# A change to a kernel

A Trainium2 kernel in Tile. Each change is traced through the code before it is run; then its result is given, and at the end why.

## The inputs

From the reference program:

~~~python
kernel_name = 'mk_adj_preln_d2_adj_128_7e5ce6'
_drawn_inputs = setup_inputs
def setup_inputs(seed: int = 0):
    np.random.seed(seed)
    _w = jnp.asarray
    def _rec_inputs():
        import jax
        import jax.numpy as jnp
        _gk = jax.random.key(seed)
        x = -0.000929 + 1 * jax.random.normal(jax.random.fold_in(_gk, 1), (3327, 128), jnp.float32)
        _w = (1.0 + jnp.arange(3327, dtype=jnp.float32)) ** -0.5
        _w = _w / _w.mean()
        _pij = jnp.clip(0.00120228 * _w[:, None] * _w[None, :], 0.0, 1.0)
        _a = jax.random.uniform(jax.random.fold_in(_gk, 2), (3327, 3327)) < _pij
        _a = jnp.logical_or(_a, jnp.eye(3327, dtype=bool))
        _af = _a.astype(jnp.float32)
        _af = _af * jax.random.uniform(jax.random.fold_in(_gk, 3), (3327, 3327), jnp.float32, 0.05, 1)
        adj = _af
        return x, adj
    x, adj = _rec_inputs()
    def _L0_gnn_setup():
        import jax, jax.numpy as jnp
        import numpy as np
        N = 8192
        F = 128
        key = jax.random.key(seed)
        k1, k2, k3 = jax.random.split(key, 3)
        x = jax.random.normal(k1, (N, F), dtype=jnp.float32)
        adj = jax.random.uniform(k2, (N, N), dtype=jnp.float32)
        limit = float(np.sqrt(6.0 / (F + F)))
        weight = jax.random.uniform(k3, (F, F), dtype=jnp.float32, minval=-limit, maxval=limit)
        return {'x': x, 'adj': adj, 'weight': weight}
    _L0_gnn_all = _L0_gnn_setup()
    _L0_gnn_in = {k: v for k, v in _L0_gnn_all.items() if k in ('weight', )}
    del _L0_gnn_all
    def _L1_gnn_setup():
        import jax, jax.numpy as jnp
        import numpy as np
        N = 1024
        D = 128
        H = 8
        key = jax.random.key(seed)
        ks = jax.random.split(key, 7)
        s = (D * H) ** (-0.5)
        return {'x': jax.random.normal(ks[0], (N, D), dtype=jnp.float32), 'spatial_encoding': jax.random.normal(ks[1], (N, N), dtype=jnp.float32), 'edge_encoding': jax.random.normal(ks[2], (N, N), dtype=jnp.float32), 'Wq': jax.random.normal(ks[3], (D * H, D), dtype=jnp.float32) * s, 'Wk': jax.random.normal(ks[4], (D * H, D), dtype=jnp.float32) * s, 'Wv': jax.random.normal(ks[5], (D * H, D), dtype=jnp.float32) * s, 'Wo': jax.random.normal(ks[6], (D, D * H), dtype=jnp.float32) * s}
    _L1_gnn_all = _L1_gnn_setup()
    _L1_gnn_in = {k: v for k, v in _L1_gnn_all.items() if k in ('Wq', 'Wk', 'Wv', 'Wo', )}
    del _L1_gnn_all
    return {
        "x": x,
        "adj": adj,
        "L0_gnn_weight": _L0_gnn_in["weight"],
        "L1_gnn_Wq": _L1_gnn_in["Wq"],
        "L1_gnn_Wk": _L1_gnn_in["Wk"],
        "L1_gnn_Wv": _L1_gnn_in["Wv"],
        "L1_gnn_Wo": _L1_gnn_in["Wo"],
    }
def setup_inputs(seed=0):
    import zlib
    import numpy as np
    out = dict(_drawn_inputs(seed))
    spreads = {}
    factors = {'L1_gnn_Wq': 8.0, 'L1_gnn_Wk': 8.0, 'L1_gnn_Wv': 6.345, 'L1_gnn_Wo': 8.0}
    for name, (base, spread) in spreads.items():
        noise = np.random.default_rng([zlib.crc32(name.encode()), seed]).standard_normal(out[name].shape)
        drawn = base * np.exp(spread * noise) if base else spread * noise
        out[name] = jnp.asarray(drawn.astype(out[name].dtype))
    for name, factor in factors.items():
        out[name] = (out[name] * factor).astype(out[name].dtype)
    return out
~~~

## The kernel

This version passes the check below. Parts that the changes do not touch are left out, as marked.

~~~python
from contextlib import ExitStack
from functools import partial
import concourse.bass as bass
import concourse.tile as tile
from concourse import mybir
from concourse._compat import with_exitstack
from concourse.masks import make_identity
F32 = mybir.dt.float32
F32R = mybir.dt.float32r
U32 = mybir.dt.uint32
AF = mybir.ActivationFunctionType
ALU = mybir.AluOpType
AX = mybir.AxisListType
PSUM = bass.MemoryType.PSUM
DRAM = bass.MemoryType.DRAM
P = 128
N = 3327
D = 128
H = 8
E = D * H
NT = (N + P - 1) // P
MJ = NT
W = 512
CHUNKS = [*((i * W, W) for i in range(5)), (5 * W, 384), (5 * W + 384, 383)]
MP = MJ * P
JH = MJ // 2
KQ = MP // 8
QUARTERS = [0, 3, 6, 9, JH]
GH = 8
C = 16
U = 16
LATE = 6
SEGMENTS = [0, *(4 * k * k for k in range(2, 29)), N]
WIDER = [*SEGMENTS[:-1:2], N]
NS = len(SEGMENTS) - 1
SLOTS = [135, 27, *[20] * 4, *[15] * 6, *[13] * (NT - 12)]
FIRST_SLOT = [sum(SLOTS[:t]) for t in range(NT + 1)]
MODERATE = 20.0
NO_EDGE = -1.0e30
X = H + 2
R = 32
LOWEST = -3.0e38
LN_EPS = 1e-5
DEG_EPS = 1e-8
class Later:
    def __init__(self):
        self.now, self.steps, self.n = 0, [], 0
    def __call__(self, tiles, step):
        self.n += 1
        self.steps.append((self.now + tiles, self.n, step))
    def run(self, upto):
        while found := sorted(x for x in self.steps if x[0] <= upto):
            self.steps.remove(found[0])
            found[0][2]()
    def tile_done(self):
        self.run(self.now)
        self.now += 1
    def rest(self):
        self.run(float("inf"))
def rows_of(t: int) -> int:
    return min(P, N - t * P)
@with_exitstack
def kernel_body(
    ctx: ExitStack,
    tc: tile.TileContext,
# ... lines 66 to 74 left out
):
    nc = tc.nc
    const = ctx.enter_context(tc.tile_pool(name="const", bufs=1))
    dram = ctx.enter_context(tc.tile_pool(name="dram", bufs=1, space=DRAM))
    ident = const.tile([P, P], F32, name="ident")
    make_identity(nc, ident)
    eps = const.tile([P, 1], F32, name="eps")
    nc.gpsimd.memset(eps, LN_EPS)
    q_d = dram.tile([D, N * H], F32, name="q_d")
    k_d = dram.tile([D, N * H], F32, name="k_d")
    v_d = dram.tile([D + 4, N * H], F32, name="v_d")
    o_d = dram.tile([D, N, H], F32, name="o_d")
    x1_d = dram.tile([N, D], F32, name="x1_d")
    qt_d = dram.tile([(D + 3) * C, MP], F32, name="qt_d")
    kt_d = dram.tile([(D + 3) * C, MP], F32, name="kt_d")
    zeros_d = dram.tile([2, W], F32, name="zeros_d")
    kn_d = dram.tile([N, E], F32, name="kn_d")
    vn_d = dram.tile([N, E + P], F32, name="vn_d")
    edges_d = dram.tile([N, D + 3, X], F32, name="edges_d")
    few = const.tile([1, 1], mybir.dt.int32, name="few")
    edge_adj = const.tile([P, FIRST_SLOT[-1]], F32, name="edge_adj")
    edge_col = const.tile([P, FIRST_SLOT[-1]], mybir.dt.int32, name="edge_col")
    nc.vector.memset(edge_adj, 0.0)
    def layernorm_relu(pool, h, xt, r):
        stats = pool.tile([P, nc.vector.BN_STATS_DIM], F32, tag="ln_stats", name="ln_stats")
        nc.vector.bn_stats(stats[:r], xt)
        mv = pool.tile([P, nc.vector.BN_AGGR_DIM], F32, tag="ln_mv", name="ln_mv")
        nc.vector.bn_aggr(mv[:r], stats[:r])
        rstd = pool.tile([P, 1], F32, tag="ln_rstd", name="ln_rstd")
        nc.scalar.activation(rstd[:r], mv[:r, 1:2], AF.Sqrt, bias=eps[:r])
        nc.vector.reciprocal(rstd[:r], rstd[:r])
        shift = pool.tile([P, 1], F32, tag="ln_shift", name="ln_shift")
# ... lines 107 to 110 left out
    def find_edges(pool, t, a, r, unfit, whole, wider, places):
# ... lines 112 to 115 left out
        value = pool.tile([P, rounds, ns, 8], F32, tag=f"value{n}", name="value")
        at = pool.tile([P, rounds, ns, 8], U32, tag=f"at{n}", name="at")
# ... lines 118 to 129 left out
        column = pool.tile([P, n], F32, tag=f"column{n}", name="column")
# ... lines 131 to 135 left out
        missed = pool.tile([P, 2], F32, tag="missed", name="missed")
# ... lines 137 to 142 left out
        top = pool.tile([P, 8 * turns], F32, tag=f"top{turns}", name="top")
        top_at = pool.tile([P, 8 * turns], U32, tag=f"top_at{turns}", name="top_at")
# ... lines 145 to 155 left out
        place = pool.tile([P, 8 * turns], F32, tag=f"place{turns}", name="place")
        nc.vector.tensor_copy(place[:r], top_at[:r])
        of = pool.tile([P, 8 * turns], F32, tag=f"of{turns}", name="of")
        if r < P:
            nc.vector.memset(of, 0.0)
        hit = pool.tile([P, 2 * NS * 8], F32, tag="hit", name="hit")
# ... lines 162 to 166 left out
        none = pool.tile([P, 8 * turns], F32, tag=f"none{turns}", name="none")
# ... lines 168 to 174 left out
    with (
        tc.tile_pool(name="l0", bufs=1) as l0,
        tc.tile_pool(name="small", bufs=4) as small,
    ):
        dis = l0.tile([P, NT], F32, name="dis")
        unfit = l0.tile([P, 3, NT], F32, name="unfit")
        nc.vector.memset(unfit, 0.0)
        minus_moderate = l0.tile([P, 1], F32, name="minus_moderate")
        nc.vector.memset(minus_moderate, -MODERATE)
        whole = l0.tile([P, 2 * NS * 8], F32, name="whole")
        for k in range(2 * NS):
            nc.gpsimd.memset(whole[:, 8 * k : 8 * k + 8], float(SEGMENTS[k % NS]))
        wider = l0.tile([P, (len(WIDER) - 1) * 8], F32, name="wider")
        for k in range(len(WIDER) - 1):
            nc.gpsimd.memset(wider[:, 8 * k : 8 * k + 8], float(WIDER[k]))
        places_i = l0.tile([P, 2 * NS * 8], mybir.dt.int32, name="places_i")
        nc.gpsimd.iota(places_i, [[1, 2 * NS * 8]], base=0, channel_multiplier=0)
        places = l0.tile([P, 2 * NS * 8], F32, name="places")
        nc.vector.tensor_copy(places, places_i)
        hs = l0.tile([P, NT, D], F32, name="hs")
        x_sb = l0.tile([P, NT, D], F32, name="x_sb")
        w0_sb = l0.tile([D, D], F32, name="w0_sb")
        nc.scalar.dma_start(out=w0_sb, in_=w0)
        wqkv = l0.tile([D, 3, E], F32, name="wqkv")
# ... lines 199 to 205 left out
        with (
            tc.tile_pool(name="adj_rows", bufs=4) as adj_rows,
            tc.tile_pool(name="junk", bufs=1) as junk,
            tc.tile_pool(name="found", bufs=2) as found,
        ):
            for t in range(NT):
                r = rows_of(t)
                a = adj_rows.tile([P, N], F32, tag="a", name="a")
                nc.sync.dma_start(out=a[:r], in_=adj[t * P : t * P + r, :])
                deg = small.tile([P, 1], F32, tag="deg", name="deg")
                by = junk.tile([P, N], F32, tag="by", name="by")
# ... lines 217 to 230 left out
                h = small.tile([P, D], F32, tag="h", name="h")
                layernorm_relu(small, h[:r], x_sb[:r, t, :], r)
                nc.vector.tensor_scalar_mul(hs[:r, t, :], h[:r], dis[:r, t : t + 1])
        with (
            tc.tile_pool(name="adj_cols", bufs=2) as adj_cols,
            tc.tile_pool(name="work", bufs=2) as work,
            tc.tile_pool(name="ps_agg", bufs=2, space=PSUM) as ps_agg,
            tc.tile_pool(name="ps_z", bufs=2, space=PSUM) as ps_z,
            tc.tile_pool(name="ps_tr", bufs=2, space=PSUM) as ps_tr,
            tc.tile_pool(name="ps_qkv", bufs=2, space=PSUM) as ps_qkv,
        ):
            ps = ps_tr.tile([D, P], F32, tag="tr", name="tr_unfit")
            peak = small.tile([P, 1], F32, tag="deg", name="peak")
# ... lines 244 to 247 left out
            for n0 in range(0, N, W):
                w = min(W, N - n0)
                at = adj_cols.tile([P, NT, W], F32, tag="at", name="at")
# ... lines 251 to 260 left out
                agg = ps_agg.tile([D, W], F32, tag="agg", name="agg")
# ... lines 262 to 275 left out
                agg_sb = work.tile([D, W], F32, tag="agg_sb", name="agg_sb")
                nc.vector.tensor_copy(agg_sb[:, :w], agg[:, :w])
                for c0 in range(0, w, P):
                    t = (n0 + c0) // P
                    r = rows_of(t)
                    z = ps_z.tile([P, D], F32, tag="z", name="z")
# ... lines 282 to 284 left out
                    y = work.tile([P, D], F32, tag="y", name="y")
                    nc.scalar.activation(y[:r], z[:r], AF.Relu, scale=dis[:r, t : t + 1])
                    x1 = work.tile([P, D], F32, tag="x1", name="x1")
                    nc.vector.tensor_add(x1[:r], y[:r], x_sb[:r, t, :])
                    nc.scalar.dma_start(out=x1_d[t * P : t * P + r, :], in_=x1[:r])
                    h = work.tile([P, D], F32, tag="h1", name="h1")
                    layernorm_relu(small, h[:r], x1[:r], r)
                    tr = ps_tr.tile([D, P], F32, tag="tr", name="tr")
                    nc.tensor.transpose(tr[:, :r], h[:r], ident[:r, :r])
                    ht = work.tile([D, P], F32, tag="ht", name="ht")
                    nc.scalar.copy(ht[:, :r], tr[:, :r])
                    qkv = work.tile([P, 3, E], F32, tag="qkv", name="qkv")
                    for i, dst in enumerate((q_d, k_d, v_d)):
                        for e0 in range(0, E, 512):
                            ps = ps_qkv.tile([P, 512], F32, tag="ps", name="ps")
# ... lines 300 to 313 left out
                        )
    def load_heads(eng, nat, src, d, n):
        by_row = src.rearrange("s (m h) -> s m h", h=H)[d : d + n, :, :]
        first = by_row[:, : (P - 1) * MJ, :].rearrange("s (p j) h -> p s j h", j=MJ)
# ... lines 318 to 321 left out
        rest = by_row[:, 112 * MJ :, :]
# ... lines 323 to 330 left out
    with (
        tc.tile_pool(name="prep", bufs=2) as prep,
        tc.tile_pool(name="ps_prep", bufs=6, space=PSUM) as ps_prep,
    ):
        none = prep.tile([P, MP], F32, tag="none", name="none")
# ... lines 336 to 343 left out
        for g in range(D // GH):
            for which, src, dst in (("q", q_d, qt_d), ("k", k_d, kt_d)):
                nat = prep.tile([P, GH, MJ, H], F32, tag="nat", name="nat")
                nc.gpsimd.memset(nat[96:P, :, MJ - 1, :], 0.0)
                load_heads(nc.sync, nat, src, g * GH, GH)
                pad = prep.tile([P, MJ, GH, C], F32R, tag="pad", name="pad")
# ... lines 350 to 354 left out
                heads_t = prep.tile([P, MP], F32R, tag="heads_t", name="heads_t")
# ... lines 356 to 360 left out
                for c in range(2):
                    for j0 in range(0, JH, 4):
                        nj = min(4, JH - j0)
                        ps = ps_prep.tile([P, 4, P], F32, tag="ps", name="ps")
# ... lines 365 to 383 left out
    def over_edges():
        with (
            tc.tile_pool(name="ps_turn", bufs=2, space=PSUM) as ps_turn,
            tc.tile_pool(name="ps_sum", bufs=1, space=PSUM) as ps_sum,
            ExitStack() as pools,
        ):
            def turned(by_head, src, n0, w, out, order):
                xs = by_head.tile([P, w * H], F32, tag=f"xs{w}", name="xs")
                nc.sync.dma_start(out=xs, in_=src[:D, n0 * H : (n0 + w) * H])
                xs = xs.rearrange("d (n h) -> d h n", h=H)
                for i in range((w + P - 1) // P):
                    r = min(P, w - i * P)
                    ps = ps_turn.tile([P, H, P], F32, tag="ps", name="ps_turn")
                    for h in range(H):
                        nc.tensor.transpose(ps[:r, h, :], xs[:, h, i * P : i * P + r], ident)
                    to = out(i).rearrange(f"p ({order}) -> p h d", h=H)
                    nc.scalar.copy(to[:r, : H // 2], ps[:r, : H // 2])
                    nc.vector.tensor_copy(to[:r, H // 2 :], ps[:r, H // 2 :])
            with (
                tc.tile_pool(name="by_head", bufs=2) as by_head,
                tc.tile_pool(name="by_node", bufs=6) as by_node,
            ):
                for src, dst, more in ((k_d, kn_d, 0), (v_d, vn_d, P)):
                    for n0 in range(0, N, W):
                        w = min(W, N - n0)
                        rows = []
                        def row(i):
                            rows.append(
                                by_node.tile([P, E + more], F32, tag=f"row{more}", name="row")
                            )
                            if more:
                                nc.gpsimd.memset(rows[-1][:, E:], 1.0)
                            return rows[-1][:, :E]
# ... lines 417 to 422 left out
            gathered = pools.enter_context(tc.tile_pool(name="gathered", bufs=1))
            first = pools.enter_context(tc.tile_pool(name="first", bufs=1))
            edge = pools.enter_context(tc.tile_pool(name="edge", bufs=2))
            kgs = [gathered.tile([P, E], F32, name=f"kg{b}") for b in range(4)]
            vgs = [gathered.tile([P, E + P], F32, name=f"vg{b}") for b in range(4)]
# ... lines 428 to 430 left out
            for t in range(NT):
                r, slots, s0 = rows_of(t), SLOTS[t], FIRST_SLOT[t]
                a = edge_adj[:, s0 : s0 + slots]
                factor = edge.tile([P, SLOTS[0]], F32, tag="factor", name="factor")
                bias = edge.tile([P, SLOTS[0]], F32, tag="bias", name="bias")
# ... lines 436 to 443 left out
                qn = edge.tile([P, E], F32, tag="qn", name="qn")
# ... lines 445 to 448 left out
                scores = pool.tile(
                    [P, SLOTS[0] if t == 0 else SLOTS[1], D], F32,
                    tag=f"scores{t == 0}", name="scores",
                )
                def gather(buffers, table, s):
                    to = buffers[turn % len(buffers)]
                    nc.gpsimd.indirect_dma_start(
                        to, None, table[:, :],
                        bass.IndirectOffsetOnAxis(
                            edge_col[:, s0 + s : s0 + s + 1].bitcast(U32), 0
                        ),
                        bounds_check=N - 1, oob_is_err=False,
                    )
                    return to
                for s in range(slots):
                    kg = gather(kgs, kn_d, s)
                    turn += 1
                    product = edge.tile([P, E], F32, tag="product", name="product")
# ... lines 467 to 474 left out
                found = edge.tile([P, D + 3, X], F32, tag="found", name="found")
                nc.gpsimd.memset(found[:, D:], 0.0)
                most = edge.tile([P, D], F32, tag="most", name="most")
# ... lines 478 to 488 left out
                sums = ps_sum.tile([P, 3, 512], F32, tag="sums", name="sums")
                for s in range(slots):
                    vg = gather(vgs, vn_d, s)
                    turn += 1
                    part = edge.tile([P, E + P], F32, tag="part", name="part")
# ... lines 494 to 500 left out
                    for b in range(3):
                        nc.tensor.matmul(
                            sums[:, b, : 3 * P], ident, part[:, b * 3 * P : (b + 1) * 3 * P],
                            start=(s == 0), stop=(s == slots - 1),
                        )
                for b in range(3):
                    nc.scalar.copy(
                        found[:, :D, 1 + 3 * b : 4 + 3 * b].rearrange("p d x -> p x d"),
                        sums[:, b, : 3 * P].rearrange("p (x d) -> p x d", d=D),
# ... lines 510 to 514 left out
    def attention(turn, sparse):
        with (
            tc.tile_pool(name="fixed", bufs=1) as fixed,
            tc.tile_pool(name="weights", bufs=14) as weights,
            tc.tile_pool(name="small", bufs=2) as small,
            tc.tile_pool(name="ps_s", bufs=2, space=PSUM) as ps_s,
            tc.tile_pool(name="ps_t", bufs=3, space=PSUM) as ps_t,
            tc.tile_pool(name="ps_o", bufs=1, space=PSUM) as ps_o,
        ):
            if not sparse:
                adj_r = [fixed.tile([P, MP], F32, name=f"adj_r{i}") for i in range(4)]
                adj_k = fixed.tile([P, 2, JH, W], F32, name="adj_k")
                sink = fixed.tile([P, 2, 512], F32, name="sink")
                for i in range(4):
                    nc.gpsimd.memset(adj_r[i][:, N:], LOWEST)
            qs = [fixed.tile([P, W], F32R, name=f"q{b}") for b in range(4)]
            ks = [fixed.tile([P, MP // 2], F32R, name=f"k{b}") for b in range(4)]
            nats = [fixed.tile([P, 2, JH, H], F32, name=f"nat{b}") for b in range(4)]
            vs = [fixed.tile([P, 2, JH, R], F32, name=f"v{b}") for b in range(2)]
            hopes = [fixed.tile([P, 4, X], F32, name=f"hope{b}") for b in range(8)]
            parts = 5 if sparse else 9
            tops = [fixed.tile([P, 4, parts], F32, name=f"top{b}") for b in range(4)]
            negs = [fixed.tile([P, 4], F32, name=f"neg{b}") for b in range(4)]
            halves = fixed.tile([P, 4, 2], F32R, name="halves")
            nc.vector.memset(halves.bitcast(F32), 0.0)
            for b in range(4):
                nc.vector.memset(qs[b].bitcast(F32), 0.0)
                nc.vector.memset(ks[b].bitcast(F32), 0.0)
                for c in range(2):
                    lo = 64 * c + 2 * C
                    nc.vector.memset(ks[b].bitcast(F32)[lo : lo + 2, :], 1.0)
            for b in range(2):
                nc.gpsimd.memset(vs[b], 0.0)
                nc.gpsimd.memset(vs[b][:, :, :, H : H + 1], 1.0)
            for b in range(4):
                nc.vector.memset(tops[b], LOWEST)
                nc.vector.memset(negs[b], 0.0)
            for b in range(8):
                nc.vector.memset(hopes[b], 0.0)
            def load(d, b, n0, w):
                q = qt_d[bass.ds(d * C, C), n0 : n0 + w]
                k = kt_d[bass.ds(d * C, C), :]
                v = v_d[bass.ds(d, 2), :].rearrange("s x -> (s x)")
                to_q, to_k = qs[b % 4].bitcast(F32), ks[b % 4].bitcast(F32)
                if sparse:
                    for i in range(0, (w + P - 1) // P, 1 if w % P else w // P):
                        r = min(P, w - i * P)
                        n = 1 if w % P else w // P
                        nc.sync.dma_start(
                            out=hopes[b][:r, i : i + n, :],
                            in_=edges_d[
                                n0 + i * P : n0 + (i + n - 1) * P + r, bass.ds(d, 1), :
                            ].rearrange("(i p) o x -> p (i o) x", i=n),
                        )
                for c in range(2):
                    lo, keys = 64 * c, slice(c * MP // 2, (c + 1) * MP // 2)
                    for at, rows in (
                        (0, q), (C, q[H:]), (C + H, q[:H]), (2 * C, zeros_d[:, :w]),
                    ):
                        at += lo
                        nc.sync.dma_start(out=to_q[at : at + rows.shape[0], :w], in_=rows)
                    for at in (lo, lo + C):
                        nc.sync.dma_start(out=to_k[at : at + C, :], in_=k[:, keys])
                    nc.sync.dma_start(
                        out=nats[b % 4][:, c].rearrange("p j h -> p (j h)"),
                        in_=v[c * MP // 2 * H : (c + 1) * MP // 2 * H].rearrange(
                            "(p x) -> p x", p=P
                        ),
                    )
            later = Later()
            def maxima(b, w):
                subs = [(i, min(P, w - i * P)) for i in range((w + P - 1) // P)]
                top, neg, q_to, k_by = tops[b % 4], negs[b % 4], qs[b % 4], ks[b % 4]
                def quarter(i, r, g, behind=1):
                    ps = ps_s.tile([P, 2, 512], F32, tag="ps", name="ps")
                    if sparse:
                        keys = slice(g * KQ, (g + 1) * KQ)
                    else:
                        keys = slice(QUARTERS[g] * P, QUARTERS[g + 1] * P)
                    n = keys.stop - keys.start
                    for c in (1 - behind, behind):
                        rows = slice(64 * c, 64 * c + 64)
                        nc.tensor.matmul(
                            ps[:r, c, :n],
                            q_to[rows, i * P : i * P + r],
                            k_by[rows, keys],
                            start=True, stop=True,
                        )
                    if sparse:
                        if i == 0 and g == 0:
                            nc.gpsimd.tensor_copy(top[:, :, 4], hopes[b][:, :, 0])
                        nc.vector.tensor_reduce(
                            top[:r, i, g : g + 1], ps[:r, :, :n], AX.XY, ALU.max
                        )
                    else:
                        for c in range(2):
                            nc.vector.tensor_tensor_reduce(
                                out=sink[:r, c, :n].rearrange("p (j k) -> p j k", k=P),
                                in0=ps[:r, c, :n].rearrange("p (j k) -> p j k", k=P),
                                in1=adj_r[i][:r].rearrange(
                                    "p (c k j) -> p c j k", c=2, j=JH
                                )[:, c, QUARTERS[g] : QUARTERS[g + 1]],
                                op0=ALU.add,
                                op1=ALU.max,
                                scale=1.0,
                                scalar=LOWEST,
                                accum_out=top[:r, i, 5 * c + g : 5 * c + g + 1],
                            )
                    if g == 3:
                        nc.vector.tensor_reduce(
                            neg[:r, i : i + 1], top[:r, i], AX.X, ALU.max, negate=True
                        )
                def halve():
                    upper, lower = halves[:, :, 0], halves[:, :, 1]
                    nc.gpsimd.tensor_copy(upper, neg)
                    nc.gpsimd.tensor_tensor(lower, neg, upper.bitcast(F32), ALU.subtract)
                def place():
                    ps = ps_s.tile([P, 2, 512], F32, tag="ps", name="pt_max")
                    for i, r in subs:
                        nc.tensor.transpose(
                            ps[:2, 0, i * P : i * P + r],
                            halves.bitcast(F32)[:r, i, :],
                            ident[:r, :r],
                        )
                    def below_q():
                        for c in range(2):
                            lo = 64 * c + 2 * C
                            nc.scalar.copy(q_to[lo : lo + 2, :w], ps[:2, 0, :w])
                    later(1, below_q)
                return [
                    *[partial(quarter, i, r, g) for i, r in subs for g in range(4)],
                    halve,
                    place,
                ]
            def attend(d, b, n0, w, others):
                subs = [(i, min(P, w - i * P)) for i in range((w + P - 1) // P)]
                even = w + w % 2
                vb = vs[b % 2]
                nc.gpsimd.tensor_copy(vb[:, :, :, :H], nats[b % 4])
                es, po = {}, []
                def weight(t):
                    c, j = t % 2, t // 2
                    m = P if t < MJ - 1 else P - 1
                    rows = slice(64 * c, 64 * c + 64)
                    ps = ps_t.tile([P, W], F32, tag="pt", name="pt")
                    nc.tensor.matmul(
                        ps[:m, :even],
                        ks[b % 4][rows, j * P : j * P + m],
                        qs[b % 4][rows, :even],
                        start=True, stop=True,
                    )
                    e = weights.tile([P, W], F32, tag="e", name="e")
                    if sparse:
                        nc.scalar.activation(e[:m, :w], ps[:m, :w], AF.Exp, scale=2.0)
                    else:
                        a = adj_k[:m, c, j, :w]
                        nc.vector.tensor_tensor(e[:m, :w], ps[:m, :w], a, ALU.add)
                        later(
                            2,
                            lambda: nc.scalar.activation(
                                e[:m, :w], e[:m, :w], AF.Exp, scale=2.0
                            ),
                        )
                    es[t] = e
                def products(ts):
                    if not po:
                        po.append(ps_o.tile([P, W], F32, tag="po", name="po"))
                    for t in ts:
                        m = P if t < MJ - 1 else P - 1
                        g = t % 4
                        nc.tensor.matmul(
                            po[0][g * R : (g + 1) * R, :w], vb[:m, t % 2, t // 2, :],
                            es.pop(t)[:m, :w],
                            start=(t < 4), stop=(t + 4 >= MJ),
                        )
                def evacuate():
                    ot = small.tile([P, W], F32, tag="ot", name="ot")
                    nc.scalar.copy(ot[:, :w], po[0][:, :w])
                    later(2, lambda: fold_up(ot))
                def fold_up(ot):
                    ps = ps_s.tile([P, 2, 512], F32, tag="ps", name="pt_out")
                    pt = ps[:, 0].rearrange("p (i g x) -> p i x g", i=4, g=4)
                    for i, r in subs:
                        nc.tensor.transpose(
                            ps[:r, 0, i * P : (i + 1) * P], ot[:, i * P : i * P + r], ident
                        )
                    later(1, lambda: divide(pt))
                def edges_weigh():
                    hope, neg = hopes[b], negs[b % 4]
                    by = small.tile([P, 4], F32, tag="by", name="by")
                    for i, r in subs if w % P else [(slice(0, len(subs)), P)]:
                        i = i if isinstance(i, slice) else slice(i, i + 1)
                        nc.gpsimd.tensor_tensor(by[:r, i], hope[:r, i, 0], neg[:r, i], ALU.add)
                        nc.scalar.activation(by[:r, i], by[:r, i], AF.Exp, scale=2.0)
                        nc.gpsimd.tensor_tensor(
                            hope[:r, i, 1:], hope[:r, i, 1:],
                            by[:r, i].rearrange("p (i o) -> p i o", o=1).to_broadcast(
                                [r, i.stop - i.start, X - 1]
                            ),
                            ALU.mult,
                        )
                def divide(pt):
                    both = small.tile([P, 4, H + 1], F32, tag="both", name="both")
                    inv = small.tile([P, 4, 1], F32, tag="inv", name="inv")
                    o = small.tile([P, 4, H], F32, tag="o", name="o")
                    for i, r in subs if w % P else [(slice(0, len(subs)), P)]:
                        i = i if isinstance(i, slice) else slice(i, i + 1)
                        n = i.stop - i.start
                        nc.vector.tensor_reduce(both[:r, i], pt[:r, i, : H + 1], AX.X, ALU.add)
                        if sparse:
                            nc.gpsimd.tensor_tensor(
                                both[:r, i], both[:r, i], hopes[b][:r, i, 1:], ALU.add
                            )
                        nc.vector.reciprocal(inv[:r, i], both[:r, i, H : H + 1])
                        nc.vector.tensor_tensor(
                            o[:r, i], both[:r, i, :H], inv[:r, i].to_broadcast([r, n, H]), ALU.mult
                        )
                        lo = n0 + i.start * P
                        nc.sync.dma_start(
                            out=o_d[bass.ds(d, 1), lo : lo + (n - 1) * P + r, :].rearrange(
                                "o (i p) h -> p (o i) h", i=n
                            ),
                            in_=o[:r, i],
                        )
                for t in range(MJ):
                    weight(t)
                    if sparse and t == 2:
                        edges_weigh()
                    for step, of_scores in others.get(t, ()):
                        step(behind=t % 2) if of_scores else step()
                    if t % 4 == 3 or t == MJ - 1:
                        later(LATE, lambda ts=range(t - t % 4, t + 1): products(ts))
                    later.tile_done()
                later(LATE, evacuate)
            for n0, w in CHUNKS:
                for d in range(3):
                    load(d, d, n0, w)
                if not sparse:
                    for i in range((w + P - 1) // P):
                        r = min(P, w - i * P)
                        nc.scalar.dma_start(
                            out=adj_r[i][:r, :N], in_=adj[n0 + i * P : n0 + i * P + r, :]
                        )
                    for c in range(2):
                        at = adj_t[c * MP // 2 : min(N, (c + 1) * MP // 2), n0 : n0 + w]
                        whole = P if c == 0 else 112
                        nc.scalar.dma_start(
                            out=adj_k[:whole, c, :, :w],
                            in_=at[: whole * JH].rearrange("(p j) n -> p j n", j=JH),
                        )
                        if c:
                            nc.scalar.dma_start(
                                out=adj_k[whole : P - 1, c, :, :w],
                                in_=at[whole * JH : (P - 1) * JH].rearrange(
                                    "(p j) n -> p j n", j=JH
                                ),
                            )
                            nc.scalar.dma_start(
                                out=adj_k[P - 1 : P, c, : JH - 1, :w],
                                in_=at[(P - 1) * JH :].rearrange("(p j) n -> p j n", p=1),
                            )
                nb = 8 if sparse else 4
                steps = [maxima(b, w) for b in range(nb)]
                ahead = (len(steps[0]) - 2) * 3 // 8
                with tc.manual_schedule():
                    for step in steps[0] + steps[1][:ahead]:
                        step()
                    later.rest()
                with tc.For_i(0, D, turn) as d, tc.manual_schedule():
                    for u in range(turn):
                        load(d + u + 3, (u + 3) % nb, n0, w)
                        rest, more = steps[(u + 1) % nb][ahead:], steps[(u + 2) % nb][:ahead]
                        place, halve, others = rest.pop(), rest.pop(), {}
                        for i, step in enumerate(rest + more):
                            t = MJ * i // len(rest + more)
                            others.setdefault(t, []).append((step, True))
                            if i == len(rest) - 1:
                                others.setdefault(t + 2, []).append((halve, False))
                                others.setdefault(t + 5, []).append((place, False))
                        attend(d + u, u % nb, n0, w, others)
                    later.rest()
    flag = nc.values_load(
        few[0:1, 0:1],
# ... lines 798 to 800 left out
    with tc.If(flag > 0) as is_sparse:
        over_edges()
        attention(U, True)
    with is_sparse.Else():
        attention(4, False)
    with (
        tc.tile_pool(name="last", bufs=3) as last_pool,
        tc.tile_pool(name="wo", bufs=1) as wo_pool,
        tc.tile_pool(name="ps_lt", bufs=2, space=PSUM) as ps_lt,
        tc.tile_pool(name="ps_l", bufs=2, space=PSUM) as ps_l,
    ):
        wo_sb = wo_pool.tile([P, H, D], F32, name="wo_sb")
        nc.scalar.dma_start(out=wo_sb, in_=wo_t.rearrange("(c p) f -> p c f", p=P))
        o_rows = o_d.rearrange("a n h -> (a n h)").rearrange("(r c) -> r c", c=E)
        for t in range(NT):
            r = rows_of(t)
            o = last_pool.tile([P, E], F32, tag="o_rows", name="o_rows")
            nc.sync.dma_start(out=o[:r], in_=o_rows[t * P : t * P + r, :])
            pt = ps_lt.tile([P, H, P], F32, tag="pt", name="pt_last")
# ... lines 820 to 823 left out
            ot = last_pool.tile([P, H, P], F32, tag="ot_last", name="ot_last")
            nc.vector.tensor_copy(ot[:, : H // 2, :r], pt[:, : H // 2, :r])
            nc.scalar.copy(ot[:, H // 2 :, :r], pt[:, H // 2 :, :r])
            po = ps_l.tile([P, D], F32, tag="po_last", name="po_last")
# ... lines 828 to 831 left out
            y = last_pool.tile([P, D], F32, tag="y_last", name="y_last")
            x1 = last_pool.tile([P, D], F32, tag="x1_last", name="x1_last")
# ... lines 834 to 836 left out
def kernel(x, adj, L0_gnn_weight, L1_gnn_Wq, L1_gnn_Wk, L1_gnn_Wv, L1_gnn_Wo):
    import numpy as np
    import concourse.bacc as bacc
    from concourse.bass_utils import run_bass_kernel_spmd
    def given(a):
        return np.ascontiguousarray(a)
    ins = {
# ... lines 844 to 854 left out
    for name, a in ins.items():
        arrays[f"in_{name}_dram"] = a
        args[name] = nc.dram_tensor(
            f"in_{name}_dram", a.shape, mybir.dt.from_np(a.dtype), kind="ExternalInput"
        ).ap()
    args["out"] = nc.dram_tensor("out_dram", (N, D), F32, kind="ExternalOutput").ap()
# ... lines 861 to 865 left out
~~~

## The check

Each version is built for the chip and then run in the instruction-level simulator with its race detector on. The run must end, and the outputs must be finite and agree with the reference within bounds. A version can fail by a data race, a semaphore race, a deadlock, NaN or inf, wrong values, a read of memory that it has not written, or a refusal by the build. The simulator fills memory that was never written with NaN and refuses most reads of bytes that still belong to an earlier tile. Tile gives a tile its slot at its first write; tiles of one tag take their slots in the order in which the code first writes them, while other ready work may be reordered; a deadlock over slots is found when the kernel is built.

## Change 1, to the kernel above

~~~diff
--- before.py
+++ after.py
@@ -24,12 +24,12 @@
 CHUNKS = [*((i * W, W) for i in range(5)), (5 * W, 384), (5 * W + 384, 383)]
 MP = MJ * P
 JH = MJ // 2
-KQ = MP // 8
-QUARTERS = [0, 3, 6, 9, JH]
+UNIT = 4
 GH = 8
 C = 16
 U = 16
 LATE = 6
+TURNED = 3
 SEGMENTS = [0, *(4 * k * k for k in range(2, 29)), N]
 WIDER = [*SEGMENTS[:-1:2], N]
 NS = len(SEGMENTS) - 1
@@ -517,14 +517,14 @@
             tc.tile_pool(name="fixed", bufs=1) as fixed,
             tc.tile_pool(name="weights", bufs=14) as weights,
             tc.tile_pool(name="small", bufs=2) as small,
-            tc.tile_pool(name="ps_s", bufs=2, space=PSUM) as ps_s,
-            tc.tile_pool(name="ps_t", bufs=3, space=PSUM) as ps_t,
+            tc.tile_pool(name="ps_s", bufs=3, space=PSUM) as ps_s,
+            tc.tile_pool(name="ps_t", bufs=4, space=PSUM) as ps_t,
             tc.tile_pool(name="ps_o", bufs=1, space=PSUM) as ps_o,
         ):
             if not sparse:
                 adj_r = [fixed.tile([P, MP], F32, name=f"adj_r{i}") for i in range(4)]
                 adj_k = fixed.tile([P, 2, JH, W], F32, name="adj_k")
-                sink = fixed.tile([P, 2, 512], F32, name="sink")
+                sink = fixed.tile([P, UNIT, P], F32, name="sink")
                 for i in range(4):
                     nc.gpsimd.memset(adj_r[i][:, N:], LOWEST)
             qs = [fixed.tile([P, W], F32R, name=f"q{b}") for b in range(4)]
@@ -532,8 +532,7 @@
             nats = [fixed.tile([P, 2, JH, H], F32, name=f"nat{b}") for b in range(4)]
             vs = [fixed.tile([P, 2, JH, R], F32, name=f"v{b}") for b in range(2)]
             hopes = [fixed.tile([P, 4, X], F32, name=f"hope{b}") for b in range(8)]
-            parts = 5 if sparse else 9
-            tops = [fixed.tile([P, 4, parts], F32, name=f"top{b}") for b in range(4)]
+            tops = [fixed.tile([P, 4, 9], F32, name=f"top{b}") for b in range(4)]
             negs = [fixed.tile([P, 4], F32, name=f"neg{b}") for b in range(4)]
             halves = fixed.tile([P, 4, 2], F32R, name="halves")
             nc.vector.memset(halves.bitcast(F32), 0.0)
@@ -584,69 +583,77 @@
             later = Later()
             def maxima(b, w):
                 subs = [(i, min(P, w - i * P)) for i in range((w + P - 1) // P)]
+                n_rows = len(subs)
                 top, neg, q_to, k_by = tops[b % 4], negs[b % 4], qs[b % 4], ks[b % 4]
-                def quarter(i, r, g, behind=1):
-                    ps = ps_s.tile([P, 2, 512], F32, tag="ps", name="ps")
+                def most_of(ps, i, n, g, tiles):
+                    to = top[:, i, g : g + 1]
                     if sparse:
-                        keys = slice(g * KQ, (g + 1) * KQ)
+                        nc.vector.tensor_reduce(to, ps, AX.X, ALU.max)
                     else:
-                        keys = slice(QUARTERS[g] * P, QUARTERS[g + 1] * P)
-                    n = keys.stop - keys.start
-                    for c in (1 - behind, behind):
-                        rows = slice(64 * c, 64 * c + 64)
-                        nc.tensor.matmul(
-                            ps[:r, c, :n],
-                            q_to[rows, i * P : i * P + r],
-                            k_by[rows, keys],
-                            start=True, stop=True,
-                        )
+                        nc.vector.tensor_tensor_reduce(
+                            out=sink[:, :n],
+                            in0=ps.rearrange("p (j k) -> p j k", k=P),
+                            in1=tiles(adj_r[i].rearrange("p (c k j) -> p c j k", c=2, j=JH)),
+                            op0=ALU.add,
+                            op1=ALU.max,
+                            scale=1.0,
+                            scalar=LOWEST,
+                            accum_out=to,
+                        )
+                def scores(ps, i, c, j0, j1):
+                    rows = slice(64 * c, 64 * c + 64)
+                    nc.tensor.matmul(
+                        ps, q_to[rows, i * P : (i + 1) * P], k_by[rows, j0 * P : j1 * P],
+                        start=True, stop=True,
+                    )
+                def part(i, n):
+                    c, j0, j1 = 1 - n % 2, n // 2 * UNIT, (n // 2 + 1) * UNIT
+                    ps = ps_s.tile([P, UNIT * P], F32, tag="ps", name="ps")
+                    scores(ps, i, c, j0, j1)
+                    if sparse and i == 0 and n == 0:
+                        nc.gpsimd.tensor_copy(top[:, :, 8], hopes[b][:, :, 0])
+                    most_of(ps, i, UNIT, n, lambda a: a[:, c, j0:j1])
+                def left(rows, c):
+                    ps = ps_s.tile([P, UNIT * P], F32, tag="ps", name="ps")
+                    parts = ps.rearrange("p (i k) -> p i k", k=P)
+                    for x, i in enumerate(rows):
+                        scores(parts[:, x], i, c, JH - 1, JH)
                     if sparse:
-                        if i == 0 and g == 0:
-                            nc.gpsimd.tensor_copy(top[:, :, 4], hopes[b][:, :, 0])
                         nc.vector.tensor_reduce(
-                            top[:r, i, g : g + 1], ps[:r, :, :n], AX.XY, ALU.max
+                            top[:, rows[0] : rows[-1] + 1, 6 + c], parts[:, : len(rows)],
+                            AX.X, ALU.max,
                         )
                     else:
-                        for c in range(2):
-                            nc.vector.tensor_tensor_reduce(
-                                out=sink[:r, c, :n].rearrange("p (j k) -> p j k", k=P),
-                                in0=ps[:r, c, :n].rearrange("p (j k) -> p j k", k=P),
-                                in1=adj_r[i][:r].rearrange(
-                                    "p (c k j) -> p c j k", c=2, j=JH
-                                )[:, c, QUARTERS[g] : QUARTERS[g + 1]],
-                                op0=ALU.add,
-                                op1=ALU.max,
-                                scale=1.0,
-                                scalar=LOWEST,
-                                accum_out=top[:r, i, 5 * c + g : 5 * c + g + 1],
-                            )
-                    if g == 3:
+                        for x, i in enumerate(rows):
+                            most_of(parts[:, x], i, 1, 6 + c, lambda a: a[:, c, JH - 1 :])
+                    if c and rows[-1] == n_rows - 1:
                         nc.vector.tensor_reduce(
-                            neg[:r, i : i + 1], top[:r, i], AX.X, ALU.max, negate=True
+                            neg[:, :n_rows], top[:, :n_rows], AX.X, ALU.max, negate=True
                         )
                 def halve():
                     upper, lower = halves[:, :, 0], halves[:, :, 1]
                     nc.gpsimd.tensor_copy(upper, neg)
                     nc.gpsimd.tensor_tensor(lower, neg, upper.bitcast(F32), ALU.subtract)
                 def place():
-                    ps = ps_s.tile([P, 2, 512], F32, tag="ps", name="pt_max")
+                    ps = ps_s.tile([P, UNIT * P], F32, tag="ps", name="pt_max")
                     for i, r in subs:
                         nc.tensor.transpose(
-                            ps[:2, 0, i * P : i * P + r],
+                            ps[:2, i * P : i * P + r],
                             halves.bitcast(F32)[:r, i, :],
                             ident[:r, :r],
                         )
                     def below_q():
-                        for c in range(2):
-                            lo = 64 * c + 2 * C
-                            nc.scalar.copy(q_to[lo : lo + 2, :w], ps[:2, 0, :w])
+                        first, second = q_to[2 * C : 2 * C + 2, :w], q_to[64 + 2 * C : 66 + 2 * C, :w]
+                        nc.scalar.copy(first, ps[:2, :w])
+                        nc.gpsimd.tensor_copy(second, first.bitcast(F32))
                     later(1, below_q)
+                groups = [range(n_rows // 2), range(n_rows // 2, n_rows)]
                 return [
-                    *[partial(quarter, i, r, g) for i, r in subs for g in range(4)],
-                    halve,
-                    place,
-                ]
-            def attend(d, b, n0, w, others):
+                    ([partial(part, i, n) for i in rows for n in range(6)],
+                     [partial(left, rows, c) for c in range(2)])
+                    for rows in groups
+                ], halve, place
+            def attend(d, b, n0, w, behind, beside):
                 subs = [(i, min(P, w - i * P)) for i in range((w + P - 1) // P)]
                 even = w + w % 2
                 vb = vs[b % 2]
@@ -690,13 +697,13 @@
                 def evacuate():
                     ot = small.tile([P, W], F32, tag="ot", name="ot")
                     nc.scalar.copy(ot[:, :w], po[0][:, :w])
-                    later(2, lambda: fold_up(ot))
+                    later(TURNED, lambda: fold_up(ot))
                 def fold_up(ot):
-                    ps = ps_s.tile([P, 2, 512], F32, tag="ps", name="pt_out")
-                    pt = ps[:, 0].rearrange("p (i g x) -> p i x g", i=4, g=4)
+                    ps = ps_s.tile([P, UNIT * P], F32, tag="ps", name="pt_out")
+                    pt = ps.rearrange("p (i g x) -> p i x g", i=4, g=4)
                     for i, r in subs:
                         nc.tensor.transpose(
-                            ps[:r, 0, i * P : (i + 1) * P], ot[:, i * P : i * P + r], ident
+                            ps[:r, i * P : (i + 1) * P], ot[:, i * P : i * P + r], ident
                         )
                     later(1, lambda: divide(pt))
                 def edges_weigh():
@@ -737,11 +744,16 @@
                             in_=o[:r, i],
                         )
                 for t in range(MJ):
-                    weight(t)
+                    if t % 2 == 0:
+                        weight(t)
+                    for step in beside.get(t, ()):
+                        step()
+                    if t % 2:
+                        weight(t)
                     if sparse and t == 2:
                         edges_weigh()
-                    for step, of_scores in others.get(t, ()):
-                        step(behind=t % 2) if of_scores else step()
+                    for step in behind.get(t, ()):
+                        step()
                     if t % 4 == 3 or t == MJ - 1:
                         later(LATE, lambda ts=range(t - t % 4, t + 1): products(ts))
                     later.tile_done()
@@ -775,23 +787,30 @@
                             )
                 nb = 8 if sparse else 4
                 steps = [maxima(b, w) for b in range(nb)]
-                ahead = (len(steps[0]) - 2) * 3 // 8
                 with tc.manual_schedule():
-                    for step in steps[0] + steps[1][:ahead]:
+                    groups, halve, place = steps[0]
+                    for step in sum((*groups[0], *groups[1], *steps[1][0][0]), []):
                         step()
+                    halve()
+                    place()
                     later.rest()
                 with tc.For_i(0, D, turn) as d, tc.manual_schedule():
                     for u in range(turn):
                         load(d + u + 3, (u + 3) % nb, n0, w)
-                        rest, more = steps[(u + 1) % nb][ahead:], steps[(u + 2) % nb][:ahead]
-                        place, halve, others = rest.pop(), rest.pop(), {}
-                        for i, step in enumerate(rest + more):
-                            t = MJ * i // len(rest + more)
-                            others.setdefault(t, []).append((step, True))
-                            if i == len(rest) - 1:
-                                others.setdefault(t + 2, []).append((halve, False))
-                                others.setdefault(t + 5, []).append((place, False))
-                        attend(d + u, u % nb, n0, w, others)
+                        groups, halve, place = steps[(u + 1) % nb]
+                        now = [groups[1], steps[(u + 2) % nb][0][0]]
+                        n, i = sum(len(parts) for parts, _ in now) // 2, 0
+                        beside, behind = {}, {}
+                        for parts, lefts in now:
+                            for x in range(0, len(parts), 2):
+                                t = 2 * (MJ // 2 * i // n)
+                                beside[t], beside[t + 1] = parts[x : x + 1], parts[x + 1 : x + 2]
+                                i += 1
+                            behind[t + 1] = list(lefts)
+                            if parts is groups[1][0]:
+                                behind.setdefault(t + 3, []).append(halve)
+                                behind.setdefault(t + 3 + TURNED, []).append(place)
+                        attend(d + u, u % nb, n0, w, behind, beside)
                     later.rest()
     flag = nc.values_load(
         few[0:1, 0:1],
~~~

### Trace

1. The hunks in order.
 - Constants: `KQ` and `QUARTERS` go; `UNIT = 4` and `TURNED = 3` arrive.
 - Pools: `ps_s` 2→3 slots, `ps_t` 3→4; `sink` becomes `[P, UNIT, P]`; `tops` always has 9 columns.
 - `maxima`: `quarter` becomes `most_of`, `scores`, `part`, `left`; `halve` stays; `place` uses a one-bank tile; `below_q` copies the second pair of rows on GpSimd; the return value is a nested tuple.
 - `evacuate`/`fold_up`: delay 2→`TURNED`, one-bank `ps`.
 - `attend` loop: `beside` and `behind` replace `others`; odd tiles run the side step before `weight`.
 - Driver: new prologue order and new schedule dictionaries.

2. Removed names. `KQ` and `QUARTERS` were printed in use only in `quarter`, which is gone. Some `over_edges` lines are left out, but those printed use slots rather than key ranges; the unseen lines cannot be checked.

3. PSUM. A `ps_s` tile is now `UNIT * P` = 512 fp32 = 2 KiB, one bank. The sum is 3 + 4 + 1 = 8 banks; before it was 2·2 + 3 + 1 = 8. The PSUM pools of `over_edges` leave with its `with`. It fits exactly. SBUF: `tops` in the sparse branch grows by 256 B per partition and `sink` in the dense one shrinks by 2 KiB.

4. Key coverage. N = 3327 gives NT = MJ = 26, MP = 3328, JH = 13. `part` with n = 0..5 has c = 1,0,1,0,1,0 and (j0, j1) = (0,4), (0,4), (4,8), (4,8), (8,12), (8,12). `left` takes j = 12 for c = 0 and 1. Each half is covered 0..1664, the span of four old quarters of 416. Columns of `top`: 0..5 from parts, 6 and 7 from `left`, 8 from `hopes`, so 9 in all. In the dense branch column 8 keeps the memset `LOWEST`. All are written before the reduction to `neg`, whose condition `c and rows[-1] == n_rows - 1` holds at the last `left` of the second group.

5. Are rows beyond r read unwritten? The last chunk has w = 383, so i = 2 has r = 127 but `q_to[rows, 256:384]` is read. Column 383 was memset to zero in `qs` and then filled by earlier chunks, so it is finite. Row 127 of `top` and `neg` is then a finite value of no meaning; `place` transposes only `[:r]`, and `edges_weigh` uses `[:r]`. In the dense branch `adj_r[i]` row 127 was filled by chunk 0's load with r = 128. `hopes` row 127 was memset or loaded earlier. No NaN enters.

6. Shapes. `parts[:, : len(rows)]` is [P, 2, 128] reduced over X to [P, 2], matching `top[:, rows[0] : rows[-1] + 1, 6 + c]`. The `neg` reduction is [P, n_rows, 9] to [P, n_rows]. Dense `part`: in0 [P, 4, 128], in1 `a[:, c, j0:j1]` [P, 4, 128], out `sink[:, :4]`. Dense `left`: `parts[:, x]` becomes [P, 1, 128], in1 `a[:, c, 12:]` [P, 1, 128]. Only one PSUM input per VectorE instruction, as the Trainium skill's PSUM page requires. The lambdas run at once, so late binding does not bite.

7. Accumulation bits and row tiles. `left` puts two matmuls with `start=True` in one bank, on disjoint columns; the second clears bits, not data, and nothing accumulates. The PSUM page also warns that different row tiles must not write one bank at once. Within a `left` all matmuls have the same c, so the same row tile; `part` has one matmul; `weight` writes its own `ps_t` tile. The pair meant to overlap (t even: `weight` c = 0 then `part` c = 1; t odd: `part` c = 0 then `weight` c = 1) is in two banks. When a slot passes from one c to the other, a reader stands between and its release is waited on.

8. Schedule, w = 512. Groups are rows 0–1 and 2–3, 12 parts each, n = 12. First list i = 0..5: t = 0, 2, 4, 6, 8, 10 (13·5//12 = 5). `behind[11]` gets the lefts, 13 `halve`, 16 `place`. Second list i = 6..11: t = 12..22, `behind[23]` its lefts. For three row blocks the groups are 1 and 2 rows, and n = (12 + 6)//2 = 9: the first list ends at 2·(65//9) = 14, lefts at 15, `halve` 17, `place` 20; the second has t = 16, 20, 22, lefts at 23. No key exceeds 25 and no `behind[t + 1] =` overwrites `halve` or `place`. Distinct i give distinct t since 13/n > 1, so no `beside` entry is lost.

9. Identity test `parts is groups[1][0]`: `now[0]` is `groups[1]`, so its list is that object; the second list belongs to another `maxima`. `halve` runs once, for u+1, after all of its maxima. The prologue does all of steps 0 and group 0 of step 1, so u = 0 continues with group 1 of step 1 and group 0 of step 2, and turn u always finds group 0 of u+1 done at u−1. With turn 16 or 4 and nb 8 or 4 the back-edge matches. `sum((...), [])` receives lists only.

10. Could slots deadlock under program order? A `ps_s` tile whose reader comes late is `pt_max` or `pt_out`. `place` at t = 16 leaves its reader to the end of t = 17; one `part` is allocated between them. For n = 9, `place` at 20 and reader at the end of 21, again one `part`. `evacuate` falls at the end of t = 6 of the next turn, `fold_up` at 9, `divide` at 10; one `part` at t = 10 lies between. Three slots suffice. `po`: products of the old turn end at t = 5, `evacuate` at 6, the new `po` is first written at the end of t = 9. `e`: before products(0..3) at 9 there are 10 live tiles, and 4..13 before the next: 10 of 14.

11. Are the row 32–33 and 96–97 writes ordered? All scores of u+1 are issued before `halve`, so the zeros from `zeros_d` are what they read; `below_q` writes after, and Tile tracks the overlap. `weight(0)` of u+1 comes after t = 25. `halves` is rewritten only in the next turn, after its transposes.

12. Is the GpSimd copy legal? `nc.gpsimd.tensor_copy(second, first.bitcast(F32))` reads SBUF partitions 32–33 and writes 96–97. No PSUM operand is involved. Both starts are multiples of 32. The source was written by ScalarE as F32R, so a second rounding changes nothing, and `halve` already has GpSimd writing F32R. The GPSIMD page says core k owns partitions 16k..16k+15 for ordinary compute, yet its warning covers a Pool instruction reading partitions a different core wrote; it does not state whether one copy may have input and output on different partitions. That remains a modest risk of refusal or wrong data. The ScalarE-to-Pool dependence is a tracked read after write, with no Pool producer of `first`.

13. `hopes`: the copy into column 8 occurs at i = 0, n = 0, in group 0, since n_rows//2 ≥ 1. For u+2 that is `hopes[(u+2) % 8]`, loaded a turn earlier. `divide` of the previous turn uses `hopes[(u−1) % 8]` at t = 10 while the load goes to (u+3) % 8, so they are distinct.

14. Weighing: no fault was established. The riskiest new access is the shifted GpSimd copy in `below_q`, supported by its SBUF operands, 32-aligned starts and tracked dependence. Slots, coverage and schedules close by count. The forecast is a pass.

Verdict before the run: it passes the check (chance of passing: 80 in 100).

### Result

The version passed the check. It also gave the right result on a Trainium2 chip.

## Why change 1 passed

A near version failed with a data race:

~~~text
PsumBankConflict: PSUM bank conflict (core 0): PE WRITE(ps_15674) and the earlier PE WRITE(ps_15674) both use PSUM bank 0, partitions 0-31, and nothing orders them: the earlier instruction is PE instruction #3422 and engine PE is only synchronized with PE instructions through #3419. PSUM collision: two Tensor Engine matmuls from different row tiles (stationary operands at SBUF partitions 64 and 0, tiling mode 64x128) write the same PSUM bank quadrant (partitions 0-127 and 0-127) without ordering. The PE array runs different row tiles of one tiling mode concurrently; on trn2 this is NRT error 1004 (PSUM_COLLISION) at 4 or more fp32 columns per matmul and silently wrong sums at 1-2 columns.
[cut]
~~~

From that version to this one (the hunks that bear on the fault; 4 others are left out):

~~~diff
--- before.py
+++ after.py
@@ -533,5 +533,5 @@
             vs = [fixed.tile([P, 2, JH, R], F32, name=f"v{b}") for b in range(2)]
             hopes = [fixed.tile([P, 4, X], F32, name=f"hope{b}") for b in range(8)]
-            tops = [fixed.tile([P, 4, 8], F32, name=f"top{b}") for b in range(4)]
+            tops = [fixed.tile([P, 4, 9], F32, name=f"top{b}") for b in range(4)]
             negs = [fixed.tile([P, 4], F32, name=f"neg{b}") for b in range(4)]
             halves = fixed.tile([P, 4, 2], F32R, name="halves")
@@ -603,29 +601,33 @@
                             accum_out=to,
                         )
-                def scores(ps, i, r, c, at, j0, j1):
+                def scores(ps, i, c, j0, j1):
                     rows = slice(64 * c, 64 * c + 64)
                     nc.tensor.matmul(
-                        ps[:r, at : at + (j1 - j0) * P],
-                        q_to[rows, i * P : i * P + r],
-                        k_by[rows, j0 * P : j1 * P],
+                        ps, q_to[rows, i * P : (i + 1) * P], k_by[rows, j0 * P : j1 * P],
                         start=True, stop=True,
                     )
-                def part(i, r, n):
-                    c, g = 1 - n % 2, n // 2
-                    ps = ps_s.tile([P, 512], F32, tag="ps", name="ps")
-                    scores(ps, i, r, c, 0, g * UNIT, (g + 1) * UNIT)
+                def part(i, n):
+                    c, j0, j1 = 1 - n % 2, n // 2 * UNIT, (n // 2 + 1) * UNIT
+                    ps = ps_s.tile([P, UNIT * P], F32, tag="ps", name="ps")
+                    scores(ps, i, c, j0, j1)
                     if sparse and i == 0 and n == 0:
-                        nc.gpsimd.tensor_copy(top[:, :, 7], hopes[b][:, :, 0])
-                    most_of(
-                        ps, i, r, n, UNIT, lambda a: a[:, c, g * UNIT : (g + 1) * UNIT]
-                    )
-                def left(i, r):
-                    ps = ps_s.tile([P, 512], F32, tag="ps", name="ps")
-                    for c in (1, 0):
-                        scores(ps, i, r, c, c * P, JH - 1, JH)
-                    most_of(ps, i, r, 6, 2, lambda a: a[:, :, JH - 1])
-                    if i == len(subs) - 1:
+                        nc.gpsimd.tensor_copy(top[:, :, 8], hopes[b][:, :, 0])
+                    most_of(ps, i, UNIT, n, lambda a: a[:, c, j0:j1])
+                def left(rows, c):
+                    ps = ps_s.tile([P, UNIT * P], F32, tag="ps", name="ps")
+                    parts = ps.rearrange("p (i k) -> p i k", k=P)
+                    for x, i in enumerate(rows):
+                        scores(parts[:, x], i, c, JH - 1, JH)
+                    if sparse:
                         nc.vector.tensor_reduce(
-                            neg[:, : i + 1], top[:, : i + 1], AX.X, ALU.max, negate=True
+                            top[:, rows[0] : rows[-1] + 1, 6 + c], parts[:, : len(rows)],
+                            AX.X, ALU.max,
+                        )
+                    else:
+                        for x, i in enumerate(rows):
+                            most_of(parts[:, x], i, 1, 6 + c, lambda a: a[:, c, JH - 1 :])
+                    if c and rows[-1] == n_rows - 1:
+                        nc.vector.tensor_reduce(
+                            neg[:, :n_rows], top[:, :n_rows], AX.X, ALU.max, negate=True
                         )
                 def halve():
@@ -646,7 +648,9 @@
                         nc.gpsimd.tensor_copy(second, first.bitcast(F32))
                     later(1, below_q)
+                groups = [range(n_rows // 2), range(n_rows // 2, n_rows)]
                 return [
-                    [*[partial(part, i, r, n) for n in range(6)], partial(left, i, r)]
-                    for i, r in subs
+                    ([partial(part, i, n) for i in rows for n in range(6)],
+                     [partial(left, rows, c) for c in range(2)])
+                    for rows in groups
                 ], halve, place
             def attend(d, b, n0, w, behind, beside):
~~~

The easiest place to break was `left`, which packs several 128-column products into one 2 KiB `ps_s` bank. The rule comes from the Trainium skill's PSUM page and from the message: TensorE writes from different row tiles of one tiling mode must not reach one bank quadrant unordered. Disjoint columns do not help.

The near version's `left` ran `for c in (1, 0):` with `scores(ps, i, r, c, c * P, JH - 1, JH)`, so operands at partitions 64 and 0 wrote one bank with only queue order between them. The message reports that geometry, 64 and 0, on bank 0 for both writes to one tile named `ps`; it names no source line, but of the printed code only the near version's `left` writes one bank of a `ps` tile from both row tiles. Each write has 128 columns, and the message gives error 1004 from 4 columns up; no chip run of the near version is shown.

Here `left(rows, c)` fixes `c` for the whole tile and packs row blocks instead: `scores(parts[:, x], i, c, JH - 1, JH)`. All writers of one tile share a row tile. A separate result per `c` needs columns 6 and 7, so the `hopes` value moves to column 8 of a 9-wide `top`.

`part` makes one matmul per tile, and a slot changes `c` only after its reader. The older `quarter` was protected by `[P, 2, 512]`, which gave each `c` its own bank.

The trace in hindsight. The forecast was right. Step 7 decided it: it states the row-tile rule and finds that within a `left` all matmuls have the same `c`. The recount agrees: 8 banks, 9 columns of `top`, keys 11, 13, 16 and 23 for four row blocks, 15, 17, 20 and 23 for three, and 10 of 14 `e` tiles live.

Step 12 left open whether the GpSimd copy from partitions 32–33 to 96–97 is accepted and correct; the build and the right chip result settle that for this copy. Cores count from each operand's start, so core 0 serves both sides, and no other printed Pool instruction touches `qs`. Step 2 could not check left-out lines for the removed names; the build settles it.

To carry over. When a change packs several small matmuls into one PSUM bank, check the start partitions of their operands: writes from different row tiles of one tiling mode must not reach one bank quadrant unordered, even on disjoint columns.
